# A change to a kernel

A Trainium2 kernel in raw Bass. Each change is traced through the code before it is run; then its result is given, and at the end why.

## The inputs

From the reference program:

~~~python
kernel_name = 'mk_flamingo_gated_d2_seqx_r8_64de3c'
~~~

The reference program's inputs, by name, type and shape:

~~~text
x: float32 [2, 256, 128]
ctx_1024: float32 [2, 512, 128]
g_xattn: float32 [2]
g_ffn: float32 [2]
L0_xattn_Wq: float32 [128, 128]
L0_xattn_bq: float32 [128]
L0_xattn_Wk: float32 [128, 128]
L0_xattn_bk: float32 [128]
L0_xattn_Wv: float32 [128, 128]
L0_xattn_bv: float32 [128]
L0_xattn_Wo: float32 [128, 128]
L0_xattn_bo: float32 [128]
L0_ffn_gate_w: float32 [8, 128]
L0_ffn_ln_w: float32 [128]
L0_ffn_ln_b: float32 [128]
L0_ffn_fc1s: float32 [8, 512, 128]
L0_ffn_b1s: float32 [8, 512]
L0_ffn_fc2s: float32 [8, 128, 512]
L0_ffn_b2s: float32 [8, 128]
L1_xattn_W_Q: float32 [128, 128]
L1_xattn_b_Q: float32 [128]
L1_xattn_W_K: float32 [128, 128]
L1_xattn_b_K: float32 [128]
L1_xattn_W_V: float32 [128, 128]
L1_xattn_b_V: float32 [128]
L1_xattn_W_O: float32 [128, 128]
L1_xattn_b_O: float32 [128]
L1_ffn_router_w: float32 [16, 128]
L1_ffn_gate_up_proj: float32 [16, 128, 256]
L1_ffn_down_proj: float32 [16, 128, 128]
L1_ffn_shared_gate_w: float32 [512, 128]
L1_ffn_shared_up_w: float32 [512, 128]
L1_ffn_shared_down_w: float32 [128, 512]
~~~

## The kernel

This version passes the check below. Parts that the changes do not touch are left out, as marked.

~~~python
from contextlib import ExitStack
import concourse.bass as bass
from concourse import mybir
P = 128
D = 128
NB = 2
SQ = 256
SK = 512
T = NB * SQ
NT = T // P
KC = SK // P
H = 16
DH = D // H
EPS = 1e-5
SCALE = DH ** -0.5
E0 = 8
CAP0 = T // E0
FF0 = 512
FC0 = FF0 // P
PR0 = E0 * CAP0 // P
E1 = 16
F1 = 128
WIN = 128
LAST = T - WIN
PLACES = T + WIN
WIDE = PLACES + WIN
PC1 = PLACES // P
MORE = T // WIN
SF = 512
SFC = SF // P
TERMS = [(i, j) for i in range(3) for j in range(3)]
NROW = len(TERMS) * DH
MROW = NROW
KROWS = NROW + 2
GH = 4
HPE = 8
NG = H // GH
UNITS = NB * NG
C_VEC = 0
V_BQ, V_BK, V_BV, V_LNW, V_LNB, V_BQ1, V_BK1, V_BV1 = range(8)
C_B1 = 8
C_GATE = C_B1 + E0 * FC0
C_ROUT = C_GATE + E0
C_END = C_ROUT + E1
K_ID = 0
K_HE = K_ID + P
K_HS = K_HE + H
K_RANK = K_HS + H
K_WSEL = K_RANK + E1
K_TRI = K_WSEL + PR0 * 3 * E0
K_IOTA = K_TRI + P
K_ONE = K_IOTA + CAP0
K_END = K_ONE + P
LN_ORDER = [0, 1, 4, 2, 3]
def ln_done(k, i):
    return LN_ORDER.index(k) * NT + i + 1
ALU = mybir.AluOpType
ACT = mybir.ActivationFunctionType
AX_X = mybir.AxisListType.X
# ... lines 60 to 62 left out
def build(nc, x, small, consts, selq, onerows, gates, rows, ctxT, w0, w1, fc1T, fc2, b2, shGU, shD, gateup, down, kscr, qscr, out):
    with ExitStack() as ctx:
        def sb(name, shape, dt=F32):
            return ctx.enter_context(nc.sbuf_tensor(name, shape, dt))
        def sem(name):
            return ctx.enter_context(nc.semaphore(name))
        bank = ctx.enter_context(nc.psum_tensor("bank", [P, 8, 512], F32))
        qscr_b = nc.dram_tensor("q_parts_b", (P, 3, SQ), BF16).ap()
        x_sb = sb("x_sb", [P, NT, D])
        small_sb = sb("small_sb", [P, C_END])
        const_sb = sb("const_sb", [P, K_END])
# ... lines 74 to 78 left out
        fc1T_sb = sb("fc1T_sb", [P, E0, FF0])
# ... lines 80 to 83 left out
        gateup_sb = fc2_sb[:].rearrange("p e f d -> p (e f d)").rearrange("p (e k) -> p e k", e=E1)
        ident = const_sb[:, K_ID:K_ID + P]
        def vec(n):
            return small_sb[:, C_VEC + n:C_VEC + n + 1]
        arena = sb("arena", [P, 6 * NT * SK])
        def at(pos, n, pattern, dt=F32, **k):
            v = arena[:, pos:pos + n]
            return (v.bitcast(dt) if dt is not F32 else v).rearrange(pattern, **k)
        def view(n, pattern, **k):
            return at(n * NT * SK, NT * SK, pattern, **k)
# ... lines 94 to 105 left out
        ones_bf = sb("ones_bf", [P, P], BF16)
        ident_bf = sb("ident_bf", [P, P], BF16)
        selq_bf = sb("selq_bf", [P, 3, HPE, NROW], BF16)
        iota_bf = sb("iota_bf", [P, CAP0], BF16)
        zeros_bf = sb("zeros_bf", [P, P], BF16)
        bvcol = sb("bvcol", [P, 2, P])
        bias = sb("bias", [P, 2, D])
        gbias = sb("gbias", [P, 2, D])
        xb_sb = sb("xb", [P, NT, D])
        qpack = fc1T_sb[:].rearrange("p e f -> p (e f)").bitcast(BF16).rearrange("p (h t) -> p h t", h=H)
        kpack = sb("kpack", [P, H, NB * SK], BF16)
        late = kpack[:].rearrange("p h s -> p (h s)").bitcast(F32)
        def late_view(at, n, pattern, dt=F32, **k):
            v = late[:, at:at + n]
            return (v.bitcast(dt) if dt is not F32 else v).rearrange(pattern, **k)
# ... lines 121 to 157 left out
        k3 = at(2048, 1536, "p (k s) -> p k s", BF16, k=3)
# ... lines 159 to 161 left out
        q3 = va0[:].rearrange("p c h d -> p (c h d)")[:, 0:768].bitcast(BF16).rearrange("p (k t) -> p k t", k=3)
# ... lines 163 to 197 left out
        moe1T = late_view(5632, PLACES, "p s -> p s")
        moe1 = late_view(6272, PLACES, "p (c d) -> p c d", c=PC1)
        iota_places = late_view(6912, PLACES, "p s -> p s")
        L = {n: sem("load_" + n) for n in ("x", "small", "const", "const_b", "gates", "rows", "ctx", "selq", "w0", "ctx_b", "w1", "fc1", "fc2",
                                           "b2", "sh", "gu", "down")}
        S = {n: sem(n) for n in (
            "half_set", "vchain", "gchain", "tanh_done", "consts_bf", "bvcol_set", "k0_ps", "v0_ps", "k0_sb",
# ... lines 205 to 209 left out
            "sc_ps", "xg_sb", "k1_ps", "v1_ps", "bias1_ps", "k1_sb", "k1_hi", "k1_rest", "k1_mid", "va1_zero", "va1_sb", "bias1_sb", "k3_sb",
            "kpack_in", "nT2_ps", "nT2_sb", "q1_ps", "q1_sb", "q3_sb", "ring_full",
            "ring_free", "minus_max_set", "mrow_ps", "mrow_sb", "mrow_in", "qp_ps", "qpack_sb", "scr_out", "scr_out_b",
            "qpack_in", "qpack1_in", "s1_ps", "probs1_sb", "pv1_ps", "outT1_sb", "attT1_ps", "attT1_sb", "o1_ps", "nT3_ps",
            "nT3_sb", "lg1_ps", "mx16_sb", "sig_e", "oh_sb", "cum1_ps", "sel1_sb", "zn_sb", "zn_p1", "zn_r1",
            "zn_p2", "zn_p3", "shg_ps", "shg_sb", "shh_sb", "shd_ps", "xs_sb", "sel1T_ps", "sel1T_sb", "zT_ps",
            "zT_sb", "gu_ps", "gate1_sb", "hid1_sb", "down_ps", "moe1T_sb", "moe1_ps", "moe1_sb",
            "iota_places_set", "count_ps", "starts_set", "general_set", "final_ps", "res3", "sigma_sb", "stored")}
        LN_MV = sem("ln_meanvar")
        LN_RS = sem("ln_rstd")
        RES = sem("residual")
        LN_N = sem("ln_normed")
        PACKB = [6, 2, 3, 4]
        TAILT = [1, 7]
        TAILO = [0, 6]
        SHB = [2, 4, 0, 2]
        SELB = [4, 4, 5, 5, 7]
        FINB = [0, 1, 4, 5]
        SCB = [6, 7, 0, 1]
        block = ctx.enter_context(nc.Block())
        @block.sync
        def _(sp):
            sp.dma_start(x_sb[:], x).then_inc(L["x"], 16)
            sp.dma_start(ctxT_sb[:, 0:SK], ctxT[:, 0:SK]).then_inc(L["ctx"], 16)
            sp.dma_start(ctxT_sb[:, SK:], ctxT[:, SK:]).then_inc(L["ctx_b"], 16)
            sp.dma_start(const_sb[:, K_RANK:], consts[:, K_RANK:]).then_inc(L["const_b"], 16)
            sp.dma_start(w1_sb[:], w1).then_inc(L["w1"], 16)
            sp.dma_start(selq_bf[:], selq).then_inc(L["selq"], 16)
            sp.dma_start(fc1T_sb[:], fc1T).then_inc(L["fc1"], 16)
            sp.dma_start(fc2_sb[:], fc2).then_inc(L["fc2"], 16)
            sp.dma_start(shGU_sb[:], shGU).then_inc(L["sh"], 16)
            sp.dma_start(shD_sb[:], shD).then_inc(L["sh"], 16)
            sp.dma_start(kpack[MROW:MROW + 2, :, :], onerows).then_inc(S["kpack_in"], 16)
            sp.wait_ge(S["k3_sb"], 1)
            sp.dma_start(kscr, k3[:]).then_inc(S["scr_out"], 16)
            sp.wait_ge(S["scr_out"], 16)
            for n, (i, j) in enumerate(TERMS):
                sp.dma_start(kpack[n * DH:(n + 1) * DH, :, :],
                             kscr[:, j, :].rearrange("(h d) s -> d h s", d=DH)).then_inc(S["kpack_in"], 16)
            sp.wait_ge(S["q3_sb"], 1)
            sp.dma_start(qscr[:, :, 0:SQ], q3[HPE * DH:, :, 0:SQ]).then_inc(S["scr_out"], 16)
            sp.wait_ge(S["scr_out"], 32)
            sp.wait_ge(S["fc1_ps"], PR0)
            for n, (i, j) in enumerate(TERMS):
                sp.dma_start(qpack[n * DH:(n + 1) * DH, HPE:, 0:SQ],
                             qscr[:, i, 0:SQ].rearrange("(h d) t -> d h t", d=DH)).then_inc(S["qpack_in"], 16)
            for u in range(UNITS):
                b, g = divmod(u, NG)
                sp.wait_ge(S["mrow_sb"], u + 1)
                for part in range(2):
                    sp.dma_start(qpack[MROW + part:MROW + part + 1, g * GH:(g + 1) * GH, b * SQ:(b + 1) * SQ],
                                 mrow[part * GH:(part + 1) * GH, u % 2, :]).then_inc(S["mrow_in"], 16)
            sp.wait_ge(S["pv1_ps"], UNITS)
            sp.dma_start(down_sb, down).then_inc(L["down"], 16)
            for i in range(NT):
                sp.wait_ge(S["res3"], i + 1)
                sp.dma_start(out[:, i, :], res[3][:, i, :]).then_inc(S["stored"], 16)
            sp.wait_ge(S["stored"], 16 * NT)
        @block.gpsimd
        def _(pool):
            pool.dma_start(small_sb[:], small).then_inc(L["small"], 16)
            pool.dma_start(gates_sb[:], gates).then_inc(L["gates"], 16)
            pool.dma_start(rows_sb[:], rows).then_inc(L["rows"], 16)
            pool.dma_start(b2_sb[:], b2).then_inc(L["b2"], 16)
            pool.memset(minus_half[:], -0.5).then_inc(S["half_set"], 1)
            pool.memset(zeros_bf[:], 0.0).then_inc(S["half_set"], 1)
            pool.wait_ge(S["half_set"], 1)
            def ln_rstd(k, i):
                pool.wait_ge(LN_MV, ln_done(k, i + 1))
                pool.tensor_scalar(rstd[:, k, i:i + 2].unsqueeze(2), meanvar[:, k, i:i + 2, 1:2], EPS, None, ALU.add)\
                    .then_inc(S["gchain"], 1)
                gc[0] += 1
                pool.wait_ge(S["gchain"], gc[0])
                pool.tensor_tensor(rstd[:, k, i:i + 2], rstd[:, k, i:i + 2], minus_half[:, i:i + 2], ALU.pow)\
                    .then_inc(LN_RS, 2)
            gc = [0]
            def link(ins):
                gc[0] += 1
                ins.then_inc(S["gchain"], 1)
                pool.wait_ge(S["gchain"], gc[0])
            def residual_bias(l, src):
                pool.wait_ge(S["tanh_done"], 1)
                pool.wait_ge(S[f"bias{l}_sb"], 1)
                link(pool.tensor_scalar(gbias[:, l, :], bias[:, l, :], tanhg[:, l:l + 1], None, ALU.mult))
                if l:
                    pool.wait_ge(RES, (1 + 1) * NT)
                for i in range(NT):
                    pool.tensor_tensor(xb_sb[:, i, :], src[:, i, :], gbias[:, l, :], ALU.add).then_inc(S[f"xb{l}"], 1)
# ... lines 298 to 308 left out
            def expert_rows(i):
                pool.wait_ge(LN_RS, ln_done(4, i))
                pool.tensor_scalar(yn[:, i, :], normed[1][:, i, :], meanvar[:, 4, i, 0:1], rstd[:, 4, i:i + 1],
                                   ALU.subtract, ALU.mult).then_inc(S["yn_sb"], 1)
# ... lines 313 to 316 left out
            pool.wait_ge(S["k1_mid"], NB)
            pool.tensor_tensor(k3[:, 2, :], k1r[:], k3[:, 1, :], ALU.subtract).then_inc(S["k3_sb"], 1)
            for i in range(1, NT):
                expert_rows(i)
# ... lines 321 to 341 left out
            for i in (0, 2):
                ln_rstd(2, i)
            pool.wait_ge(S["q3_sb"], 2)
            pool.dma_start(qscr_b, q3[:, :, SQ:]).then_inc(S["scr_out_b"], 16)
            residual_bias(1, res[1])
            pool.wait_ge(S["scr_out_b"], 16)
            pool.wait_ge(S["fc1_ps"], PR0)
            for n, (i, j) in enumerate(TERMS):
                pool.dma_start(qpack[n * DH:(n + 1) * DH, :, SQ:],
                               qscr_b[:, i, :].rearrange("(h d) t -> d h t", d=DH)).then_inc(S["qpack1_in"], 16)
            gu_part = E1 // UNITS
            def gate_up_part(u):
                pool.wait_ge(S["mrow_sb"], u + 1)
                pool.dma_start(gateup_sb[:, u * gu_part:(u + 1) * gu_part, :],
                               gateup[:, u * gu_part:(u + 1) * gu_part, :]).then_inc(L["gu"], 16)
            pool.wait_ge(S["fc2_ps"], PR0)
            for u in range(NG):
                gate_up_part(u)
            ln_rstd(3, 0)
            for u in range(NG, UNITS):
                gate_up_part(u)
            ln_rstd(3, 2)
            pool.wait_ge(S["s1_ps"], UNITS * GH)
            pool.iota(iota_places, [[1, PLACES]], base=0, channel_multiplier=0,
                      allow_small_or_imprecise_dtypes=True).then_inc(S["iota_places_set"], 1)
# ... lines 367 to 376 left out
        def _(pe):
            def mm(o, lhsT, rhs, start=True, stop=True, **k):
                return pe.matmul(o, lhsT, rhs, start=start, stop=stop, **k)
            def transpose(o, src, n=P):
                return pe.transpose(o, src, ident[0:n, 0:n])
            def normed0_turned(i):
                pe.wait_ge(LN_N, 0 * NT + i + 1)
                transpose(bank[:, 4 + i, 0:P], normed[0][:, i, :]).then_inc(S["nT0_ps"], 1)
            def keys0(b):
                mm(bank[:, b, :], w0_sb[:, 1, :], ctxT_sb[:, b * SK:(b + 1) * SK]).then_inc(S["k0_ps"], 1)
            def queries0(i):
                pe.wait_ge(S["nT0_sb"], i + 1)
                if i >= 2:
                    pe.wait_ge(S["q0_sb"], i - 1)
                mm(bank[:, 2 + i % 2, 0:P], w0_sb[:, 0, :], normedT[0][:, i, :]).then_inc(S["q0_ps"], 1)
            def scores0(i):
                pe.wait_ge(S["k0_sb"], i // 2 + 1)
                pe.wait_ge(S["q0_sb"], i + 1)
                mm(bank[:, 4 + i, :], q0T[:, i, :], k0[:, i // 2, :]).then_inc(S["sc0_ps"], 1)
# ... lines 396 to 421 left out
            def probs0_turned(i):
                pe.wait_ge(S["probs0_sb"], i + 1)
                if i == 0:
                    pe.wait_ge(S["bias0_sb"], 1)
                if i >= 2:
                    pe.wait_ge(S["va0_sb"], KC * (i - 1))
                for c in range(KC):
                    ins = transpose(bank[:, i, c * P:(c + 1) * P], probs0[:, i, c * P:(c + 1) * P])
                ins.then_inc(S["p0T_ps"], 1)
            def weighted0(i):
                pe.wait_ge(S["p0T_sb"], i + 1)
                pe.wait_ge(S["va0_sb"], KC * (i // 2 + 1))
                for c in range(KC):
                    ins = mm(bank[:, 4 + i, 0:H * (DH + 1)], probs0T[:, i, c * P:(c + 1) * P],
                             va0[:, (i // 2) * KC + c, :, :], start=c == 0, stop=c == KC - 1)
                ins.then_inc(S["pv0_ps"], 1)
            def attention0_turned(i):
                pe.wait_ge(S["att0"], i + 1)
                transpose(bank[:, i, 0:P], att[0][:, i, :, :]).then_inc(S["attT0_ps"], 1)
            def project0(i):
                pe.wait_ge(S["attT0_sb"], i + 1)
                mm(bank[:, 4 + i, 0:D], attT[0][:, i, :], w0_sb[:, 3, :]).then_inc(S["o0_ps"], 1)
# ... lines 444 to 490 left out
            def count_before(pb, mask, n):
                for i in range(NT):
                    for k in range(i):
                        mm(bank[:, pb, i * n:(i + 1) * n], ones_bf[:], mask[:, k, :], start=k == 0, stop=False)
                    ins = mm(bank[:, pb, i * n:(i + 1) * n], tri_bf[:], mask[:, i, :], start=i == 0)
                return ins
# ... lines 497 to 525 left out
            for c in range(PR0):
                if c == 2:
                    pe.wait_ge(S["sel0T_sb"], PR0)
                for e in (2 * c, 2 * c + 1):
                    for f in range(FC0):
                        o = (e % 2 * FC0 + f) * CAP0
                        ins = mm(bank[:, SCB[c], o:o + CAP0], fc1T_sb[:, e, f * P:(f + 1) * P],
                                 yT[:, e * CAP0:(e + 1) * CAP0])
                ins.then_inc(S["fc1_ps"], 1)
            pe.wait_ge(L["fc2"], 16)
            for c in range(PR0):
                pe.wait_ge(S["hidg_sb"], c + 1)
                if c == 3:
                    pe.wait_ge(S["kept_sb"], 1)
                for f in range(FC0):
                    for u in range(2):
                        ins = mm(bank[u * CAP0:(u + 1) * CAP0, 2 + c, 0:D], hidg[:, c, u, f, :],
                                 fc2_sb[:, 2 * c + u, f, :], start=f == 0, stop=f == FC0 - 1)
                ins.then_inc(S["fc2_ps"], 1)
            pe.wait_ge(S["moe0_sb"], PR0)
            for i in range(NT):
                for c in range(PR0):
# ... lines 548 to 556 left out
            pe.wait_ge(S["q1_sb"], NT)
            pe.wait_ge(S["q3_sb"], 1)
            pe.wait_ge(L["selq"], 16)
            ring = [0]
            def next_ring():
                n = ring[0]
                ring[0] += 1
                before = [k for k in range(n) if RING_BANK[k] == RING_BANK[n]]
                if not before:
                    pass
                elif RING[before[-1]][0] == "max":
                    pe.wait_ge(S["mrow_sb"], RING[before[-1]][1] + 1)
                else:
                    pe.wait_ge(S["ring_free"], READ[before[-1]])
                return RING_BANK[n]
            def pack_q(pair):
                for h in (2 * pair, 2 * pair + 1):
                    for part in range(3):
                        ins = mm(bank[0:NROW, PACKB[pair], (h % 2) * SQ:(h % 2 + 1) * SQ], selq_bf[:, part, h, :],
                                 q3[:, part, 0:SQ], start=part == 0, stop=part == 2)
                ins.then_inc(S["qp_ps"], 1)
            def raw_scores(u, j, qt):
                b, g = divmod(u, NG)
                h = g * GH + j
                t0 = b * SQ + qt * P
                r = next_ring()
                mm(bank[:, r, :], qpack[0:NROW, h, t0:t0 + P], kpack[0:NROW, h, b * SK:(b + 1) * SK])\
                    .then_inc(S["ring_full"], 1)
            def max_rows(u):
                r = next_ring()
                pe.wait_ge(S["minus_max_set"], u + 1)
                for qt in range(2):
                    ins = pe.transpose(bank[0:2 * GH, r, :].bitcast(BF16)[:, qt * P:(qt + 1) * P],
                                       minus_max[:, u % 2, qt, :, :], ident_bf[:])
                ins.then_inc(S["mrow_ps"], 1)
            def scores(u, j):
# ... lines 593 to 595 left out
                if n >= 2:
                    pe.wait_ge(S["probs1_sb"], n - 1)
                else:
                    pe.wait_ge(S["qpack_sb"], HPE // 2)
                if j == 0:
                    pe.wait_ge(S["mrow_in"], 32 * (u + 1))
                for kc in range(KC):
                    s0 = b * SK + kc * P
                    ins = mm(bank[:, 2 + 2 * (n % 2) + kc // 2, (kc % 2) * SQ:(kc % 2 + 1) * SQ],
                             kpack[0:KROWS, h, s0:s0 + P], qpack[0:KROWS, h, b * SQ:(b + 1) * SQ])
                ins.then_inc(S["s1_ps"], 1)
            def weighted(u, kc):
                b, g = divmod(u, NG)
                if kc == 0:
                    pe.wait_ge(S["probs1_sb"], (u + 1) * GH)
                    if u >= 1:
                        pe.wait_ge(S["outT1_sb"], u)
                    else:
                        pe.wait_ge(S["qpack_sb"], 1)
                for j in range(GH):
                    ins = mm(bank[32 * j:32 * j + 32, 6, 0:SQ], va1[:, b * KC + kc, g * GH + j, :],
                             probs1[:, (u % 2) * GH + j, kc, :], start=kc == 0, stop=kc == KC - 1)
                if kc == KC - 1:
                    ins.then_inc(S["pv1_ps"], 1)
            def out_rows(u):
                pe.wait_ge(S["outT1_sb"], u + 1)
                r = next_ring()
                for qt in range(2):
                    ins = transpose(bank[:, r, qt * P:(qt + 1) * P], outT1[:, u % 2, qt * P:(qt + 1) * P])
                ins.then_inc(S["ring_full"], 1)
            pack_q(0)
            pack_q(1)
            pe.wait_ge(S["kpack_in"], 16 * (len(TERMS) + 1))
            for s in range(UNITS + 5):
                for j in range(GH):
                    if s * GH + j < HPE:
                        pe.wait_ge(S["qpack_sb"], (s * GH + j) // 2 + 1)
                    elif s * GH + j == HPE:
                        pe.wait_ge(S["qpack_in"], 16 * len(TERMS))
                    elif (s, j) == (NG, 0):
                        pe.wait_ge(S["qpack1_in"], 16 * len(TERMS))
                    if s < UNITS:
                        raw_scores(s, j, 0)
# ... lines 639 to 643 left out
                        max_rows(s - 1)
                    if j == 2 and 0 <= s - 4 < UNITS:
                        out_rows(s - 4)
                    if (s, j) in ((0, 0), (0, 1)):
                        pack_q(2 + j)
                    if 0 <= s - 3 < UNITS:
                        for kc in ((), (0, 1), (2,), (3,))[j]:
                            weighted(s - 3, kc)
                    if (s, j) == FIRST_ATT:
                        pe.wait_ge(S["ring_free"], READ[SPARE_FROM])
                        for i in range(2):
                            transpose(bank[:, 1, i * P:(i + 1) * P], att[1][:, i, :, :]).then_inc(S["attT1_ps"], 1)
                    if (s, j) == FIRST_OUT:
                        pe.wait_ge(S["attT1_sb"], 2)
                        for i in range(2):
                            mm(bank[:, 1, (2 + i) * P:(3 + i) * P], attT[1][:, i, :], w1_sb[:, 3, :]).then_inc(S["o1_ps"], 1)
                    if (s, j) == FIRST_NORM:
                        for i in range(2):
                            pe.wait_ge(LN_N, 3 * NT + i + 1)
                            transpose(bank[:, 1, i * P:(i + 1) * P], normed[3][:, i, :]).then_inc(S["nT3_ps"], 1)
            pe.wait_ge(S["ring_free"], READ[-1])
            pe.wait_ge(S["nT3_sb"], 2)
            for i in (2, 3):
                transpose(bank[:, TAILT[i - 2], 0:P], att[1][:, i, :, :]).then_inc(S["attT1_ps"], 1)
            for i in (2, 3):
                pe.wait_ge(S["attT1_sb"], i + 1)
                mm(bank[:, TAILO[i - 2], 0:D], attT[1][:, i, :], w1_sb[:, 3, :]).then_inc(S["o1_ps"], 1)
            def shared_gate_up(f, k, tokens):
                return mm(bank[:, SHB[f] + k, tokens], shGU_sb[:, k, f * P:(f + 1) * P],
                          normedT[3][:].rearrange("p i t -> p (i t)")[:, tokens])
            pe.wait_ge(L["sh"], 32)
            pe.wait_ge(S["probs1_sb"], UNITS * GH)
            for f in range(2):
                for k in range(2):
# ... lines 678 to 686 left out
            def shared_in(f):
                for k in range(2):
                    ins = shared_gate_up(f, k, slice(SQ if f < 2 else 0, T))
                    if (f, k) == (0, 0):
                        pe.wait_ge(S["oh_sb"], 1)
                        for i in range(NT):
                            cnt = mm(bank[:, 6, NT * E1:(NT + 1) * E1], ones_bf[:], oh[:, i, :],
                                     start=i == 0, stop=i == NT - 1)
                        cnt.then_inc(S["count_ps"], 1)
                        count_before(7, oh, E1).then_inc(S["cum1_ps"], 1)
                ins.then_inc(S["shg_ps"], 1)
            gate_ps, up_ps, down_ps = (bank[:, b:b + 2, :].rearrange("p b n -> p (b n)") for b in (0, 2, 4))
            def no_window(at_bank):
                for w, n in ((0, T), (1, WIDE - T)):
                    mm(bank[:, at_bank + w, 0:n], zeros_bf[:], selq_bf[:].rearrange("p k h r -> p (k h r)")[:, 0:n])
            def gate_up(e, at):
                for k, o in ((0, gate_ps), (1, up_ps)):
                    ins = mm(o[:, bass.ds(at, WIN)], gateup_sb[:, e, k * F1:(k + 1) * F1], zT[:, bass.ds(at, WIN)])
                return ins
            def project(e, at):
                return mm(down_ps[:, bass.ds(at, WIN)], down_sb[:, e, :], hid1[:, bass.ds(at, WIN)])
            def shared_down(i):
                for f in range(SFC):
                    ins = mm(bank[:, 6, i * P:(i + 1) * P], shh[:, f, i * P:(i + 1) * P], shD_sb[:, f, :],
                             start=f == 0, stop=f == SFC - 1)
                return ins
            def routed(over):
                first = []
                def load_starts(n):
                    for e in range(len(first), min(len(first) + n, E1)):
                        first.append(pe.value_load(starts_int[0:1, e:e + 1], min_val=0, max_val=PLACES))
                def general(one):
                    for e in range(E1):
                        for k in range(MORE):
                            n = e * MORE + k
                            one(e, pe.value_load(general_int[0:1, n:n + 1], min_val=0, max_val=PLACES))
# ... lines 723 to 746 left out
                                     start=i == 0 and part == 0, stop=i == NT - 1 and part == 2)
                    ins.then_inc(S["zT_ps"], 1)
                load_starts(3)
                pe.wait_ge(L["gu"], 16 * UNITS)
                pe.wait_ge(S["zT_sb"], 2)
                pe.wait_ge(S["iota_places_set"], 2)
                for e in range(E1 - 1):
# ... lines 754 to 791 left out
        def _(act):
# ... lines 793 to 796 left out
            def copies(ps, sbs, dst, src):
                for i in range(NT):
                    act.wait_ge(S[ps], i + 1)
                    act.copy(dst(i), src(i)).then_inc(S[sbs], 1)
# ... lines 801 to 826 left out
            act.activation(ex[:], ex[:], ACT.Exp).then_inc(S["ex0"], 1)
            act.wait_ge(L["const"], 16)
            act.wait_ge(L["const_b"], 16)
            act.copy(tri_bf[:], const_sb[:, K_TRI:K_TRI + P]).then_inc(S["consts_bf"], 1)
            act.copy(ones_bf[:], const_sb[:, K_ONE:K_ONE + P]).then_inc(S["consts_bf"], 1)
            act.copy(ident_bf[:], ident).then_inc(S["consts_bf"], 1)
            act.copy(iota_bf[:], const_sb[:, K_IOTA:K_IOTA + CAP0]).then_inc(S["consts_bf"], 1)
            act.wait_ge(S["k1_rest"], 1)
            for b in range(NB):
                act.copy(k3[:, 1, b * SK:(b + 1) * SK], k1r[:, b * SK:(b + 1) * SK]).then_inc(S["k1_mid"], 1)
            act.wait_ge(S["va1_zero"], 2)
            for c in range(NB * KC):
# ... lines 839 to 841 left out
            act.wait_ge(S["bias1_ps"], 1)
            act.copy(bias[:, 1, :], bank[:, 6, 0:D]).then_inc(S["bias1_sb"], 1)
            act.wait_ge(S["yn_sb"], NT)
            act.copy(yn3[:, 0, :, :], yn[:]).then_inc(S["yn_p1"], 1)
            act.wait_ge(S["yn_r1"], 1)
            act.copy(yn3[:, 1, :, :], ynr[:]).then_inc(S["yn_p2"], 1)
            act.wait_ge(S["sel0T_ps"], NT)
            for c in range(PR0):
                act.copy(sel0T[:, c, :], bank[:, c, 0:T // 2].bitcast(BF16)).then_inc(S["sel0T_sb"], 1)
            for c in range(PR0):
                act.wait_ge(S["hid_sb"], c + 1)
                act.activation(hidg[:, c, :, :, :], hid[:, c, :, :, :], ACT.Gelu_apprx_tanh).then_inc(S["hidg_sb"], 1)
            copies("nT2_ps", "nT2_sb", lambda i: normedT[2][:, i, :], lambda i: bank[:, 2 + i, 0:P])
            for i in range(NT):
                act.wait_ge(S["q1_ps"], i + 1)
                act.activation(q1[:, i * P:(i + 1) * P], bank[:, SCB[i], 0:P], ACT.Identity, bias=vec(V_BQ1))\
                    .then_inc(S["q1_sb"], 1)
            act.wait_ge(S["fc1_ps"], PR0)
            def pack(pair):
                act.wait_ge(S["qp_ps"], pair + 1)
                act.copy(qpack[0:NROW, 2 * pair:2 * pair + 2, 0:SQ],
                         bank[0:NROW, PACKB[pair], :].rearrange("p (h t) -> p h t", h=2)).then_inc(S["qpack_sb"], 1)
            act.activation(sig[:, 0, :], gates_sb[:], ACT.Exp)
            pack(0)
            pack(1)
            for s in range(UNITS + 5):
                for j in range(GH):
                    if j == 0 and 0 <= s - 4 < UNITS:
                        u = s - 4
                        act.wait_ge(S["pv1_ps"], u + 1)
                        if u >= 2:
                            act.wait_ge(S["ring_full"], OUT_ITEM[u - 2])
                        act.copy(outT1[:, u % 2, :], bank[:, 6, 0:SQ]).then_inc(S["outT1_sb"], 1)
                    if 0 <= s - 2 < UNITS:
                        n = (s - 2) * GH + j
                        act.wait_ge(S["s1_ps"], n + 1)
                        if s - 2 >= 2:
                            act.wait_ge(S["pv1_ps"], s - 3)
                        act.activation(probs1[:, n % (2 * GH), :, :],
                                       bank[:, 2 + 2 * (n % 2):4 + 2 * (n % 2), :], ACT.Exp, scale=SCALE)\
                            .then_inc(S["probs1_sb"], 1)
                    if j == max_slot(s) and 0 <= s - 1 < UNITS:
                        u = s - 1
# ... lines 885 to 887 left out
                        r = RING_BANK[RING.index(("max", u))]
                        act.copy(mrow[:, u % 2, :], bank[0:2 * GH, r, :].bitcast(BF16)[:, 0:SQ])\
                            .then_inc(S["mrow_sb"], 1)
                    if (s, j) in ((0, 0), (0, 1)):
                        pack(2 + j)
                    if (s, j) == FIRST_ATT:
                        act.wait_ge(S["attT1_ps"], 2)
                        act.copy(attT[1][:, 0:2, :].rearrange("p i t -> p (i t)"), bank[:, 1, 0:SQ])\
                            .then_inc(S["attT1_sb"], 2)
                    if (s, j) == FIRST_NORM:
                        act.wait_ge(S["nT3_ps"], 2)
                        act.copy(normedT[3][:, 0:2, :].rearrange("p i t -> p (i t)"), bank[:, 1, 0:SQ])\
                            .then_inc(S["nT3_sb"], 2)
            for i in (2, 3):
                act.wait_ge(S["attT1_ps"], i + 1)
                act.copy(attT[1][:, i, :], bank[:, TAILT[i - 2], 0:P]).then_inc(S["attT1_sb"], 1)
            for i in (2, 3):
                act.wait_ge(S["nT3_ps"], i + 1)
                act.copy(normedT[3][:, i, :], bank[:, TAILT[i - 2], 0:P]).then_inc(S["nT3_sb"], 1)
            act.wait_ge(S["mx16_sb"], 1)
            act.activation(sig[:, 0, :], mx16[:], ACT.Exp, scale=-1.0).then_inc(S["sig_e"], 1)
            for f in range(SFC):
# ... lines 910 to 913 left out
                if f == 1:
                    act.wait_ge(S["zn_sb"], NT)
                    act.copy(zn3[:, 0, :, :], zn[:]).then_inc(S["zn_p1"], 1)
                if f == 2:
                    act.wait_ge(S["zn_r1"], 1)
                    act.copy(zn3[:, 1, :, :], znr[:]).then_inc(S["zn_p2"], 1)
            act.wait_ge(S["sel1T_ps"], NT)
            for c in reversed(range(PC1)):
# ... lines 922 to 936 left out
            def link(ins):
                chain[0] += 1
                ins.then_inc(S["vchain"], 1)
                dve.wait_ge(S["vchain"], chain[0])
            def ln_stats(k, i, src):
                link(dve.bn_stats(stats[:, k, i, :], src))
                dve.bn_aggr(meanvar[:, k, i, :], stats[:, k, i, :]).then_inc(LN_MV, 1)
            def ln_apply(k, i):
                dve.wait_ge(LN_RS, ln_done(k, i))
                dve.tensor_scalar(normed[k][:, i, :], ln_in[k][:, i, :], meanvar[:, k, i, 0:1], rstd[:, k, i:i + 1],
                                  ALU.subtract, ALU.mult).then_inc(LN_N, 1)
# ... lines 948 to 967 left out
            def masked_v(b):
                dve.wait_ge(S["v0_ps"], (b + 1) * KC)
                for c in range(b * KC, (b + 1) * KC):
                    dve.tensor_tensor(va0[:, c, :, 0:DH],
                                      bank[:, 2 + b, (c % KC) * P:(c % KC + 1) * P].rearrange("p (h d) -> p h d", d=DH),
                                      hs.unsqueeze(2).to_broadcast([P, H, DH]), ALU.mult).then_inc(S["va0_sb"], 1)
# ... lines 974 to 1064 left out
                dve.tensor_tensor(q3[:, 2, t], q1r[:, t], q3[:, 1, t], ALU.subtract).then_inc(S["q3_sb"], 1)
            def residual3(i):
                dve.wait_ge(S["o1_ps"], max(i + 1, 2))
                dve.wait_ge(S["xb1"], i + 1)
                o = bank[:, 1, (2 + i) * P:(3 + i) * P] if i < 2 else bank[:, TAILO[i - 2], 0:D]
                dve.scalar_tensor_tensor(out=res[2][:, i, :], in0=o, scalar=tanhg[:, 1:2],
                                         in1=xb_sb[:, i, :], op0=ALU.mult, op1=ALU.add).then_inc(RES, 1)
                dve.wait_ge(RES, 2 * NT + i + 1)
                ln_stats(3, i, res[2][:, i, :])
            high_at = {}
            def unit_max(u):
                b, g = divmod(u, NG)
                return mx1[:, b * 2:b * 2 + 2, g * GH:(g + 1) * GH]
            def max_high(u):
                dve.wait_ge(S["ring_free"], MAXED[u])
                if u >= 2:
                    dve.wait_ge(S["mrow_ps"], u - 1)
                dve.tensor_scalar(minus_max[:, u % 2, :, 0, :], unit_max(u), -1.0, None, ALU.mult).then_inc(S["vchain"], 1)
                chain[0] += 1
                high_at[u] = chain[0]
            def max_low(u):
                dve.wait_ge(S["vchain"], high_at[u])
                dve.scalar_tensor_tensor(out=minus_max[:, u % 2, :, 1, :], in0=unit_max(u), scalar=-1.0,
                                         in1=minus_max[:, u % 2, :, 0, :], op0=ALU.mult, op1=ALU.subtract)\
                    .then_inc(S["minus_max_set"], 1)
# ... lines 1090 to 1136 left out
            def shared_hidden(f):
                dve.wait_ge(S["shg_sb"], f + 1)
                dve.tensor_tensor(shh[:, f, :], bank[:, SHB[f] + 1, :], sgate[:, f % 2, :], ALU.mult)\
                    .then_inc(S["shh_sb"], 1)
# ... lines 1141 to 1184 left out
def max_slot(s):
    return 1 if s < UNITS else 0
def ring_items():
    items = []
    for s in range(UNITS + 5):
        for j in range(GH):
            if s < UNITS:
                items += [("score", s, j, 0), ("score", s, j, 1)]
            if j == max_slot(s) and 0 <= s - 1 < UNITS:
                items.append(("max", s - 1))
            if j == 2 and 0 <= s - 4 < UNITS:
                items.append(("out", s - 4))
    return items
RING = ring_items()
RING_BANK = [(7, 0, 1)[n % 3] for n in range(len(RING))]
LAST_SCORE = RING.index(("score", UNITS - 1, GH - 1, 1))
SPARE_FROM = max(n for n in range(LAST_SCORE + 1) if RING_BANK[n] == 1)
RING_BANK[LAST_SCORE + 1:] = [(7, 0)[n % 2] for n in range(len(RING) - LAST_SCORE - 1)]
FIRST_ATT, FIRST_OUT, FIRST_NORM = (UNITS, 1), (UNITS, 3), (UNITS + 1, 3)
READ = [sum(it[0] != "max" for it in RING[:n + 1]) for n in range(len(RING))]
MAXED = [READ[RING.index(("score", u, GH - 1, 1))] for u in range(UNITS)]
OUT_ITEM = [READ[RING.index(("out", u))] for u in range(UNITS)]
def kernel(**a):
# ... lines 1208 to 1214 left out
    small = np.concatenate(
        [col("L0_xattn_bq"), col("L0_xattn_bk"), col("L0_xattn_bv"), col("L0_ffn_ln_w"), col("L0_ffn_ln_b"),
         col("L1_xattn_b_Q"), col("L1_xattn_b_K"), col("L1_xattn_b_V"),
         a["L0_ffn_b1s"].reshape(E0 * FC0, P).T, a["L0_ffn_gate_w"].T, a["L1_ffn_router_w"].T], axis=1)
# ... lines 1219 to 1224 left out
    consts = np.concatenate(
        [np.eye(P, dtype=f32), (p[:, None] // DH == heads).astype(f32), (p[:, None] % H == heads).astype(f32),
         np.tile(np.arange(E1, 0, -1, dtype=f32), (P, 1)), wsel.reshape(P, -1),
         (p[:, None] < p[None, :]).astype(f32), np.tile(np.arange(1, CAP0 + 1, dtype=f32), (P, 1)),
         np.ones((P, P), f32)], axis=1)
    selq = np.zeros((P, 3, HPE, NROW), mybir.dt.np(BF16))
# ... lines 1231 to 1235 left out
    arrays = {
        "x": tiles, "small": small, "consts": consts, "selq": selq, "onerows": np.ones((2, H, NB * SK), mybir.dt.np(BF16)),
        "gates": np.tile(np.concatenate([a["g_xattn"], a["g_ffn"]]), (P, 1)),
# ... lines 1239 to 1252 left out
    for name, v in arrays.items():
        feed[f"in_{name}"] = np.ascontiguousarray(v)
        aps[name] = nc.dram_tensor(f"in_{name}", v.shape, mybir.dt.from_np(v.dtype), kind="ExternalInput").ap()
    kscr = nc.dram_tensor("k_parts", (P, 3, NB * SK), BF16).ap()
    qscr = nc.dram_tensor("q_parts", ((H - HPE) * DH, 3, T), BF16).ap()
    out = nc.dram_tensor("out", (P, NT, D), F32, kind="ExternalOutput").ap()
# ... lines 1259 to 1263 left out
~~~

## The check

Each version is built for the chip and then run in the instruction-level simulator with its race detector on. The run must end, and the outputs must be finite and agree with the reference within bounds. A version can fail by a data race, a semaphore race, a deadlock, NaN or inf, wrong values, a read of memory that it has not written, or a refusal by the build. The simulator fills memory that was never written with NaN and refuses most reads of bytes that still belong to an earlier tile. The race detector takes semaphore waits and drains, with what follows from them, as order. Queue order serves between TensorE's matmuls and transposes, except in the row-tile case below; on another engine it does not order a compute instruction's write after an earlier compute instruction's read, whatever the distance. It also counts as data races, when nothing orders them, two engines on one PSUM bank and 32-partition quadrant, reads included; two matmuls from different row tiles of one tiling mode into one bank and quadrant; and two Pool instructions in which different Q7 cores both read or both write the same 16 partitions, the cores being counted from each operand's start partition. A wait on an engine's compute instruction covers its earlier compute instructions. Most reads of SBUF or PSUM bytes last written under another tensor's name are refused, padding included.

## Change 1, to the kernel above

~~~diff
--- before.py
+++ after.py
@@ -67,7 +67,8 @@
         def sem(name):
             return ctx.enter_context(nc.semaphore(name))
         bank = ctx.enter_context(nc.psum_tensor("bank", [P, 8, 512], F32))
-        qscr_b = nc.dram_tensor("q_parts_b", (P, 3, SQ), BF16).ap()
+        krows = kscr.rearrange("p k s -> (p k) s").rearrange("(j d h) s -> j d h s", j=3, d=DH)
+        qrows = nc.dram_tensor("q_rows", (3, DH, H, SQ), BF16).ap()
         x_sb = sb("x_sb", [P, NT, D])
         small_sb = sb("small_sb", [P, C_END])
         const_sb = sb("const_sb", [P, K_END])
@@ -106,13 +107,15 @@
         ones_bf = sb("ones_bf", [P, P], BF16)
         ident_bf = sb("ident_bf", [P, P], BF16)
         selq_bf = sb("selq_bf", [P, 3, HPE, NROW], BF16)
+        selq_up = sb("selq_up", [P, 3, HPE, NROW], BF16)
         iota_bf = sb("iota_bf", [P, CAP0], BF16)
         zeros_bf = sb("zeros_bf", [P, P], BF16)
         bvcol = sb("bvcol", [P, 2, P])
         bias = sb("bias", [P, 2, D])
         gbias = sb("gbias", [P, 2, D])
         xb_sb = sb("xb", [P, NT, D])
-        qpack = fc1T_sb[:].rearrange("p e f -> p (e f)").bitcast(BF16).rearrange("p (h t) -> p h t", h=H)
+        qpack = fc1T_sb[:].rearrange("p e f -> p (e f)").bitcast(BF16)\
+            .rearrange("p (b h t) -> p b h t", b=NB, h=H)
         kpack = sb("kpack", [P, H, NB * SK], BF16)
         late = kpack[:].rearrange("p h s -> p (h s)").bitcast(F32)
         def late_view(at, n, pattern, dt=F32, **k):
@@ -198,7 +201,7 @@
         moe1T = late_view(5632, PLACES, "p s -> p s")
         moe1 = late_view(6272, PLACES, "p (c d) -> p c d", c=PC1)
         iota_places = late_view(6912, PLACES, "p s -> p s")
-        L = {n: sem("load_" + n) for n in ("x", "small", "const", "const_b", "gates", "rows", "ctx", "selq", "w0", "ctx_b", "w1", "fc1", "fc2",
+        L = {n: sem("load_" + n) for n in ("x", "small", "const", "const_b", "gates", "rows", "ctx", "selq", "selq_up", "w0", "ctx_b", "w1", "fc1", "fc2",
                                            "b2", "sh", "gu", "down")}
         S = {n: sem(n) for n in (
             "half_set", "vchain", "gchain", "tanh_done", "consts_bf", "bvcol_set", "k0_ps", "v0_ps", "k0_sb",
@@ -210,7 +213,7 @@
             "sc_ps", "xg_sb", "k1_ps", "v1_ps", "bias1_ps", "k1_sb", "k1_hi", "k1_rest", "k1_mid", "va1_zero", "va1_sb", "bias1_sb", "k3_sb",
             "kpack_in", "nT2_ps", "nT2_sb", "q1_ps", "q1_sb", "q3_sb", "ring_full",
             "ring_free", "minus_max_set", "mrow_ps", "mrow_sb", "mrow_in", "qp_ps", "qpack_sb", "scr_out", "scr_out_b",
-            "qpack_in", "qpack1_in", "s1_ps", "probs1_sb", "pv1_ps", "outT1_sb", "attT1_ps", "attT1_sb", "o1_ps", "nT3_ps",
+            "qpack1_in", "s1_ps", "probs1_sb", "pv1_ps", "outT1_sb", "attT1_ps", "attT1_sb", "o1_ps", "nT3_ps",
             "nT3_sb", "lg1_ps", "mx16_sb", "sig_e", "oh_sb", "cum1_ps", "sel1_sb", "zn_sb", "zn_p1", "zn_r1",
             "zn_p2", "zn_p3", "shg_ps", "shg_sb", "shh_sb", "shd_ps", "xs_sb", "sel1T_ps", "sel1T_sb", "zT_ps",
             "zT_sb", "gu_ps", "gate1_sb", "hid1_sb", "down_ps", "moe1T_sb", "moe1_ps", "moe1_sb",
@@ -219,7 +222,7 @@
         LN_RS = sem("ln_rstd")
         RES = sem("residual")
         LN_N = sem("ln_normed")
-        PACKB = [6, 2, 3, 4]
+        PACKB = [6, 2, 3, 4, 5, 2, 3, 4]
         TAILT = [1, 7]
         TAILO = [0, 6]
         SHB = [2, 4, 0, 2]
@@ -235,29 +238,24 @@
             sp.dma_start(const_sb[:, K_RANK:], consts[:, K_RANK:]).then_inc(L["const_b"], 16)
             sp.dma_start(w1_sb[:], w1).then_inc(L["w1"], 16)
             sp.dma_start(selq_bf[:], selq).then_inc(L["selq"], 16)
+            sp.dma_start(selq_up[HPE * DH:, :, :, :], selq[0:HPE * DH, :, :, :]).then_inc(L["selq_up"], 16)
             sp.dma_start(fc1T_sb[:], fc1T).then_inc(L["fc1"], 16)
             sp.dma_start(fc2_sb[:], fc2).then_inc(L["fc2"], 16)
             sp.dma_start(shGU_sb[:], shGU).then_inc(L["sh"], 16)
             sp.dma_start(shD_sb[:], shD).then_inc(L["sh"], 16)
             sp.dma_start(kpack[MROW:MROW + 2, :, :], onerows).then_inc(S["kpack_in"], 16)
             sp.wait_ge(S["k3_sb"], 1)
-            sp.dma_start(kscr, k3[:]).then_inc(S["scr_out"], 16)
-            sp.wait_ge(S["scr_out"], 16)
-            for n, (i, j) in enumerate(TERMS):
-                sp.dma_start(kpack[n * DH:(n + 1) * DH, :, :],
-                             kscr[:, j, :].rearrange("(h d) s -> d h s", d=DH)).then_inc(S["kpack_in"], 16)
-            sp.wait_ge(S["q3_sb"], 1)
-            sp.dma_start(qscr[:, :, 0:SQ], q3[HPE * DH:, :, 0:SQ]).then_inc(S["scr_out"], 16)
-            sp.wait_ge(S["scr_out"], 32)
-            sp.wait_ge(S["fc1_ps"], PR0)
-            for n, (i, j) in enumerate(TERMS):
-                sp.dma_start(qpack[n * DH:(n + 1) * DH, HPE:, 0:SQ],
-                             qscr[:, i, 0:SQ].rearrange("(h d) t -> d h t", d=DH)).then_inc(S["qpack_in"], 16)
+            for d in range(DH):
+                sp.dma_start(krows[:, d, :, :].rearrange("j h s -> h j s"), k3[d:P:DH, :, :]).then_inc(S["scr_out"], 16)
+            sp.wait_ge(S["scr_out"], 16 * DH)
+            for i in range(3):
+                sp.dma_start(kpack[3 * i * DH:3 * (i + 1) * DH, :, :], krows.rearrange("j d h s -> (j d) h s"))\
+                    .then_inc(S["kpack_in"], 16)
             for u in range(UNITS):
                 b, g = divmod(u, NG)
                 sp.wait_ge(S["mrow_sb"], u + 1)
                 for part in range(2):
-                    sp.dma_start(qpack[MROW + part:MROW + part + 1, g * GH:(g + 1) * GH, b * SQ:(b + 1) * SQ],
+                    sp.dma_start(qpack[MROW + part:MROW + part + 1, b, g * GH:(g + 1) * GH, :],
                                  mrow[part * GH:(part + 1) * GH, u % 2, :]).then_inc(S["mrow_in"], 16)
             sp.wait_ge(S["pv1_ps"], UNITS)
             sp.dma_start(down_sb, down).then_inc(L["down"], 16)
@@ -342,25 +340,15 @@
             for i in (0, 2):
                 ln_rstd(2, i)
             pool.wait_ge(S["q3_sb"], 2)
-            pool.dma_start(qscr_b, q3[:, :, SQ:]).then_inc(S["scr_out_b"], 16)
+            for d in range(DH):
+                pool.dma_start(qrows[:, d, :, :].rearrange("i h t -> h i t"), q3[d:P:DH, :, SQ:]).then_inc(S["scr_out_b"], 16)
             residual_bias(1, res[1])
-            pool.wait_ge(S["scr_out_b"], 16)
+            pool.wait_ge(S["scr_out_b"], 16 * DH)
             pool.wait_ge(S["fc1_ps"], PR0)
             for n, (i, j) in enumerate(TERMS):
-                pool.dma_start(qpack[n * DH:(n + 1) * DH, :, SQ:],
-                               qscr_b[:, i, :].rearrange("(h d) t -> d h t", d=DH)).then_inc(S["qpack1_in"], 16)
-            gu_part = E1 // UNITS
-            def gate_up_part(u):
-                pool.wait_ge(S["mrow_sb"], u + 1)
-                pool.dma_start(gateup_sb[:, u * gu_part:(u + 1) * gu_part, :],
-                               gateup[:, u * gu_part:(u + 1) * gu_part, :]).then_inc(L["gu"], 16)
-            pool.wait_ge(S["fc2_ps"], PR0)
-            for u in range(NG):
-                gate_up_part(u)
-            ln_rstd(3, 0)
-            for u in range(NG, UNITS):
-                gate_up_part(u)
-            ln_rstd(3, 2)
+                pool.dma_start(qpack[n * DH:(n + 1) * DH, 1, :, :], qrows[i, :, :, :]).then_inc(S["qpack1_in"], 16)
+            for i in (0, 2):
+                ln_rstd(3, i)
             pool.wait_ge(S["s1_ps"], UNITS * GH)
             pool.iota(iota_places, [[1, PLACES]], base=0, channel_multiplier=0,
                       allow_small_or_imprecise_dtypes=True).then_inc(S["iota_places_set"], 1)
@@ -557,6 +545,7 @@
             pe.wait_ge(S["q1_sb"], NT)
             pe.wait_ge(S["q3_sb"], 1)
             pe.wait_ge(L["selq"], 16)
+            pe.wait_ge(L["selq_up"], 16)
             ring = [0]
             def next_ring():
                 n = ring[0]
@@ -570,17 +559,20 @@
                     pe.wait_ge(S["ring_free"], READ[before[-1]])
                 return RING_BANK[n]
             def pack_q(pair):
+                if pair >= PACKB.index(PACKB[pair]) + 1:
+                    pe.wait_ge(S["qpack_sb"], PACKB.index(PACKB[pair]) + 1)
                 for h in (2 * pair, 2 * pair + 1):
+                    rows = slice(0, HPE * DH) if h < HPE else slice(HPE * DH, P)
+                    pick = selq_bf if h < HPE else selq_up
                     for part in range(3):
-                        ins = mm(bank[0:NROW, PACKB[pair], (h % 2) * SQ:(h % 2 + 1) * SQ], selq_bf[:, part, h, :],
-                                 q3[:, part, 0:SQ], start=part == 0, stop=part == 2)
+                        ins = mm(bank[0:NROW, PACKB[pair], (h % 2) * SQ:(h % 2 + 1) * SQ], pick[rows, part, h % HPE, :],
+                                 q3[rows, part, 0:SQ], start=part == 0, stop=part == 2)
                 ins.then_inc(S["qp_ps"], 1)
             def raw_scores(u, j, qt):
                 b, g = divmod(u, NG)
                 h = g * GH + j
-                t0 = b * SQ + qt * P
                 r = next_ring()
-                mm(bank[:, r, :], qpack[0:NROW, h, t0:t0 + P], kpack[0:NROW, h, b * SK:(b + 1) * SK])\
+                mm(bank[:, r, :], qpack[0:NROW, b, h, qt * P:(qt + 1) * P], kpack[0:NROW, h, b * SK:(b + 1) * SK])\
                     .then_inc(S["ring_full"], 1)
             def max_rows(u):
                 r = next_ring()
@@ -596,13 +588,13 @@
                 if n >= 2:
                     pe.wait_ge(S["probs1_sb"], n - 1)
                 else:
-                    pe.wait_ge(S["qpack_sb"], HPE // 2)
+                    pe.wait_ge(S["qpack_sb"], H // 2)
                 if j == 0:
                     pe.wait_ge(S["mrow_in"], 32 * (u + 1))
                 for kc in range(KC):
                     s0 = b * SK + kc * P
                     ins = mm(bank[:, 2 + 2 * (n % 2) + kc // 2, (kc % 2) * SQ:(kc % 2 + 1) * SQ],
-                             kpack[0:KROWS, h, s0:s0 + P], qpack[0:KROWS, h, b * SQ:(b + 1) * SQ])
+                             kpack[0:KROWS, h, s0:s0 + P], qpack[0:KROWS, b, h, :])
                 ins.then_inc(S["s1_ps"], 1)
             def weighted(u, kc):
                 b, g = divmod(u, NG)
@@ -628,10 +620,8 @@
             pe.wait_ge(S["kpack_in"], 16 * (len(TERMS) + 1))
             for s in range(UNITS + 5):
                 for j in range(GH):
-                    if s * GH + j < HPE:
+                    if s < NG:
                         pe.wait_ge(S["qpack_sb"], (s * GH + j) // 2 + 1)
-                    elif s * GH + j == HPE:
-                        pe.wait_ge(S["qpack_in"], 16 * len(TERMS))
                     elif (s, j) == (NG, 0):
                         pe.wait_ge(S["qpack1_in"], 16 * len(TERMS))
                     if s < UNITS:
@@ -644,8 +634,8 @@
                         max_rows(s - 1)
                     if j == 2 and 0 <= s - 4 < UNITS:
                         out_rows(s - 4)
-                    if (s, j) in ((0, 0), (0, 1)):
-                        pack_q(2 + j)
+                    if 2 + s * GH + j < H // 2:
+                        pack_q(2 + s * GH + j)
                     if 0 <= s - 3 < UNITS:
                         for kc in ((), (0, 1), (2,), (3,))[j]:
                             weighted(s - 3, kc)
@@ -747,7 +737,7 @@
                                      start=i == 0 and part == 0, stop=i == NT - 1 and part == 2)
                     ins.then_inc(S["zT_ps"], 1)
                 load_starts(3)
-                pe.wait_ge(L["gu"], 16 * UNITS)
+                pe.wait_ge(L["gu"], 32)
                 pe.wait_ge(S["zT_sb"], 2)
                 pe.wait_ge(S["iota_places_set"], 2)
                 for e in range(E1 - 1):
@@ -851,6 +841,10 @@
             for c in range(PR0):
                 act.wait_ge(S["hid_sb"], c + 1)
                 act.activation(hidg[:, c, :, :, :], hid[:, c, :, :, :], ACT.Gelu_apprx_tanh).then_inc(S["hidg_sb"], 1)
+            for half in range(2):
+                act.wait_ge(S["fc2_ps"], 2 * (half + 1))
+                act.dma_start(gateup_sb[:, half * E0:(half + 1) * E0, :], gateup[:, half * E0:(half + 1) * E0, :])\
+                    .then_inc(L["gu"], 16)
             copies("nT2_ps", "nT2_sb", lambda i: normedT[2][:, i, :], lambda i: bank[:, 2 + i, 0:P])
             for i in range(NT):
                 act.wait_ge(S["q1_ps"], i + 1)
@@ -859,7 +853,7 @@
             act.wait_ge(S["fc1_ps"], PR0)
             def pack(pair):
                 act.wait_ge(S["qp_ps"], pair + 1)
-                act.copy(qpack[0:NROW, 2 * pair:2 * pair + 2, 0:SQ],
+                act.copy(qpack[0:NROW, 0, 2 * pair:2 * pair + 2, :],
                          bank[0:NROW, PACKB[pair], :].rearrange("p (h t) -> p h t", h=2)).then_inc(S["qpack_sb"], 1)
             act.activation(sig[:, 0, :], gates_sb[:], ACT.Exp)
             pack(0)
@@ -888,8 +882,8 @@
                         r = RING_BANK[RING.index(("max", u))]
                         act.copy(mrow[:, u % 2, :], bank[0:2 * GH, r, :].bitcast(BF16)[:, 0:SQ])\
                             .then_inc(S["mrow_sb"], 1)
-                    if (s, j) in ((0, 0), (0, 1)):
-                        pack(2 + j)
+                    if 2 + s * GH + j < H // 2:
+                        pack(2 + s * GH + j)
                     if (s, j) == FIRST_ATT:
                         act.wait_ge(S["attT1_ps"], 2)
                         act.copy(attT[1][:, 0:2, :].rearrange("p i t -> p (i t)"), bank[:, 1, 0:SQ])\
~~~

### Trace

**Step 1. The hunks in order.**
- Setup: `qscr_b` goes; `krows` is a (3, 8, 16, 1024) view of `kscr`, and `qrows` is a new DRAM tensor (3, 8, 16, 256).
- SBUF: `selq_up` is added, 3·8·72·2 = 3456 bytes per partition. `qpack` becomes `[P, 2, 16, 256]` over `fc1T_sb`.
- Semaphores: `selq_up` is added and `qpack_in` removed.
- `PACKB` grows to eight banks, `[6, 2, 3, 4, 5, 2, 3, 4]`.
- sync: `selq_up` load added; eight strided stores into `krows` on `scr_out`; three loads into `kpack` on `kpack_in`; the q round trip for the first batch removed; `mrow` targets reindexed.
- gpsimd: eight stores into `qrows`, nine loads into `qpack` batch 1; the gate/up loads removed.
- tensor: a wait on `selq_up`; `pack_q` uses 64-row operands and a bank wait; `raw_scores` and `scores` reindexed; `qpack_sb` waits changed; the pack schedule extended; `gu` wait becomes 32.
- scalar: two gate/up DMAs added after the Gelu loop; `pack` reindexed and run for eight pairs.

**Step 2. Views of the key scratch.** Does `krows` address `kscr` consistently? `kscr` has 128·3 = 384 rows of 1024, and 3·8·16 = 384. The store for d takes `k3[d:P:DH, :, :]`, 16 partitions d, d+8, …, d+120, which are h·8+d, and writes `[j, d, h]`. For d=0, partition 8 is head 1; for d=4, partition 12 is head 1; for d=7, partition 127 is head 15. The partition step sits in dim 0. The Trainium skill's SBUF page demands a one-row step of compute engines; its DMA page says the DGE takes the partition from dim 0 only, so dim 0 carrying the move is the form that page allows. The eight stores give `scr_out` 128, and `sp.wait_ge(S["scr_out"], 16 * DH)` asks for 128. That wait is met in full and closes the DRAM read after write.

**Step 3. Loads into `kpack`.** The target is `kpack[3 * i * DH:3 * (i + 1) * DH]`: i=0 rows 0–23, i=1 rows 24–47, i=2 rows 48–71. Row 24i+8j+d equals n·8+d with n = 3i+j, the old layout. Rows 72–73 come from `onerows`. The data is right.

Now the count. The increments of `kpack_in` in the printed code are 16 from `onerows` and 16 from each of three loads: 16 + 48 = 64. Before, it was 16 + 9·16 = 160.

The reader is an unchanged context line in the tensor hunk: `pe.wait_ge(S["kpack_in"], 16 * (len(TERMS) + 1))`. `TERMS` is still nine pairs, so it asks for 160. Could a left-out line add 96? In the passing code the printed increments alone make 160, exactly the wait, and the hunks show no other increment being added. Each `then_inc` adds 16 once per DMA. The semaphore stops at 64, and TensorE stops before its `for s in range(UNITS + 5)` loop.

**Step 4. What then stops.** `raw_scores(0, 0, 0)` is never issued, so `ring_full` gets nothing further, no maximum is taken and `mrow_sb` stays at 0. sync blocks on `sp.wait_ge(S["mrow_sb"], u + 1)` at u=0. ACT does `pack(0)` and `pack(1)`, whose `qp_ps` 1 and 2 come from the two `pack_q` calls before the blocked wait, then blocks in `pack(2)` on `qp_ps` 3. gpsimd blocks at `ln_rstd(3, 0)` or at `s1_ps`. Nothing supplies the missing 96.

**Step 5. Does something fail before that?** `pack_q(0)` and `pack_q(1)` run before the block. Their operands are rows 0–63 of `selq_bf` and `q3`, 72 output columns, two heads of 256 fp32 in one bank, 2 KiB. Both `L["selq"]` and `L["selq_up"]` are awaited. Banks 6 and 2: `q1_sb` at `NT` covers ACT's earlier copies out of bank 6 and, by the same engine's earlier instructions, the `nT2` copies out of banks 2–5. Both pairs use the same row tile. No conflict appears.

**Step 6. `selq_up` contents.** Only partitions 64–127 are written, from `selq` rows 0–63. Reads take `slice(HPE * DH, P)` = 64–127 with `h % HPE`. No unwritten partition is read. For h=8, rows 64–71 are picked; for h=15, rows 120–127, provided `selq` places head h at rows 8h, whose fill lines are left out.

**Step 7. Bank reuse in the later pairs.** Pair 5 on bank 2 waits `qpack_sb` 2, pair 6 waits 3, pair 7 waits 4, which are the copies of pairs 1, 2 and 3. Pair 4 uses bank 5, without an earlier pair. The row tile changes at pair 4 only, and each reused bank has ACT's copy between the two tiles, so these are ordered.

**Step 8. Gate/up loads on ACT.** Half 0 overwrites `fc2_sb` experts 0–3 after `fc2_ps` 2, which covers c=0 and 1, that is experts 0–3. Half 1 waits for 4 and overwrites experts 4–7. The `gu` semaphore reaches 32, matching `pe.wait_ge(L["gu"], 32)`. This count was updated, unlike `kpack_in`.

**Step 9. The second q scratch.** Eight stores give `scr_out_b` 128, awaited as `16 * DH`. Nine loads give `qpack1_in` 144, awaited as `16 * len(TERMS)`. Writes into `qpack` follow `fc1_ps` at `PR0`, after the last read of `fc1T_sb`. These close.

**Step 10. Space and build.** `selq_up` adds 3456 bytes; the total cannot be formed since allocations are left out. No operand printed breaks a rule of the Trainium skill.

**Step 11. Weighing.** One fault is certain on every schedule: `kpack_in` ends at 64 and TensorE waits for 160. No race, unwritten read or refusal is seen ahead of it. The forecast is a hang before the second layer's first raw score, with sync, ACT and gpsimd stuck behind TensorE.

Verdict before the run: it deadlocks (chance of passing: 2 in 100).

### Result

The version deadlocked.

~~~text
DeadlockException: Deadlock detected!
simulate(): machine quiescent with 30 timeline(s) still parked — deadlock:
  core 0 I-234: parked on SemWait { wait: SyncWait { sync_type: semaphore, id: 250, ant_name: Some("ln_meanvar"), wait_mode: sem_ge_imm, wait_value: Some(18), wait_reg: None }, receive_overhead_ns: 35 }
  core 0 I-6046: parked on SemWait { wait: SyncWait { sync_type: semaphore, id: 201, ant_name: Some("qp_ps"), wait_mode: sem_ge_imm, wait_value: Some(3), wait_reg: None }, receive_overhead_ns: 8 }
[cut]
~~~

## Trying a fix

Step 3 found it: `kpack_in` ends at 64 against TensorE's wait for 160. `qp_ps` 3 is ACT in `pack(2)`; `ln_meanvar` 18 is gpsimd in `ln_rstd(3, 0)`, both downstream of TensorE. The wait must ask for one `onerows` load plus three key loads, 64.

~~~diff
--- before.py
+++ after.py
@@ -618,5 +618,5 @@
             pack_q(0)
             pack_q(1)
-            pe.wait_ge(S["kpack_in"], 16 * (len(TERMS) + 1))
+            pe.wait_ge(S["kpack_in"], 16 * (3 + 1))
             for s in range(UNITS + 5):
                 for j in range(GH):
~~~

The wait now equals all four increments, so it still covers every byte of `kpack` and TensorE enters its loop. The eight-pair pack schedule and the waits on `gu`, `scr_out_b` and `qpack1_in` add up. The main risk is a left-out wait on `scr_out` or `scr_out_b` with an old count, or bytes of `q3` reused before the later packs read them. Those would show only now. A pass is more likely than not. Chance of passing: 77 in 100.

The patched version passed the check.

The run confirms that a wait for 64 clears the hang, and no second fault showed; the patched version was not run on a chip. The patch cures the fault and gives up nothing of the change. The forecast's "covers every byte of `kpack`" is too wide: the four DMAs write rows 0 to 73, which are the rows that the printed matmuls read. Its risk about old counts and reuse of `q3`'s bytes was a guess at left-out lines, and the run met no such failure.

## Why change 1 failed

The deciding rule comes from the code's arithmetic: a wait above the sum of all increments of its semaphore is never met. Before the change, nine loads and `onerows` supplied exactly what the unchanged wait asked for. The new wait is again the full total, so all four DMAs must land before the first score. A chip would hang as well: the Trainium skill's page on debugging hangs names unsatisfiable semaphore waits as a cause. That was not run there.

The trace in hindsight. Step 3 decided it, and it also answered whether left-out lines could supply the missing increments. Step 4 held as well: it placed ACT and gpsimd where the message shows them parked. Step 6 rested on the left-out `selq` fill, and step 10 formed no space total. The patched version, which differs from the failing one only in the wait, settles those two for the check, along with the bank order in step 7, the `gu` count in step 8 and the q scratch in step 9.

To carry over. When a change merges or splits DMAs that feed one semaphore, re-add all its increments and compare the sum with every wait on it, including waits on other engines that the diff shows only as context.
